# A change to a kernel

A Trainium2 kernel in Tile for eight cores. Each change is traced through the code before it is run; then its result is given, and at the end why.

## The inputs

From the reference program:

~~~python
kernel_name = 'mk_flamingo_gated_d1_seqx_r8_20ba4e'
~~~

The reference program's inputs, by name, type and shape, before any split over the cores:

~~~text
x: bfloat16 [1, 1024, 128]
ctx_768: bfloat16 [1, 6404, 96]
g_xattn: bfloat16 [1]
g_ffn: bfloat16 [1]
L0_xattn_Wq: bfloat16 [128, 128]
L0_xattn_bq: bfloat16 [128]
L0_xattn_Wk: bfloat16 [96, 128]
L0_xattn_bk: bfloat16 [128]
L0_xattn_Wv: bfloat16 [96, 128]
L0_xattn_bv: bfloat16 [128]
L0_ffn_W1: bfloat16 [8, 128, 512]
L0_ffn_b1: bfloat16 [8, 512]
L0_ffn_W2: bfloat16 [8, 512, 128]
L0_ffn_b2: bfloat16 [8, 128]
L0_ffn_Wr: bfloat16 [128, 8]
L0_ffn_br: bfloat16 [8]
~~~

## The kernel

This version passes the check below.

~~~python
from concourse import bass, mybir
from concourse.masks import make_identity
F32 = mybir.dt.float32
BF16 = mybir.dt.bfloat16
I32 = mybir.dt.int32
L_MIN, L_MAX = 1e-15, 1e15
ACT = mybir.ActivationFunctionType
ALU = mybir.AluOpType
AX = mybir.AxisListType
ET = mybir.EngineType
def input_shard_spec():
    return {"x": (None, ("core_a", "core_b", "hbm"), None)}
def kernel(tc, ins, outs):
    nc = tc.nc
    x, ctx = ins["x"], ins["ctx_768"]
    out = outs[0]
    D, T, E, H = 128, 96, 8, 512
    sizes = [4, 8, 4, 8, 8, 8, 8, 3]
    first = [sum(sizes[:g]) for g in range(len(sizes))]
    SH, SH0 = 4, 16
    shared = (3, 4, 5, 6)
    groups = [list(range(4 * g, 4 * g + 4)) for g in range(4)]
    groups += [[SH0 + 4 * r + 2 * k + c for r in range(4 * h, 4 * h + 4) for c in range(2)] for h in range(2) for k in range(2)]
    groups += [[48, 49, 50]]
    G = len(groups)
    scale = 128.0 ** -0.5
    act, dve, pe, pool, sp = nc.scalar, nc.vector, nc.tensor, nc.gpsimd, nc.sync
    with tc.sbuf_pool(name="sb", bufs=1) as sb, tc.psum_pool(name="P", bufs=1) as P:
        halves = [sb.tile([128, 4, 128], BF16, name="every%d" % h) for h in range(2)]
        ctxT_sh = [sb.tile([T, 8, 2, 128], BF16, name="ctxT_sh%d" % k) for k in range(2)]
        cc_ctx = tc.collective(replica_groups=[list(range(8))], shared_outs=[t[:] for t in ctxT_sh + halves], sems=4)
        cc = cc_ctx.__enter__()
        cnt = [0]
        def bank(b, shape, dt, n="t"):
            cnt[0] += 1
            nm = "%s_%d" % (n, cnt[0])
            return P.tile(shape, dt, offset=2048 * b, name=nm, tag=nm)
        def S(shape, dt, n):
            return sb.tile(shape, dt, name=n, tag=n)
        with tc.manual_schedule(engines={ET.PE, ET.Activation, ET.DVE, ET.Pool, ET.SP}):
            x_bf = S([128, D], BF16, "x_bf")
            wq = S([128, 128], BF16, "wq")
            wk = S([96, 128], BF16, "wk")
            bq = S([128, 1], BF16, "bq")
            wv = S([98, 129], BF16, "wv")
            gg = S([128, 2], BF16, "gg")
            w1 = S([128, E, H], BF16, "w1")
            w2 = S([128, E, 4 * 128], BF16, "w2")
            warm = S([128, 512], BF16, "warm")
            dve.memset(warm[:], 0.0)
            dve.memset(wv[:, 128:129], 0.0)
            dve.memset(wv[96:98, 0:128], 0.0)
            dve.memset(wv[96:98, 128:129], 1.0)
            dve.memset(wv[96:97, 128:129], 0.0)
            c_view = ctx[0, 0:6400, :].rearrange("(p n) d -> p (n d)", p=128)
            c_nat = {}
            def c_nat_tile(g):
                n = min(50, first[g] + sizes[g]) - first[g]
                if g not in c_nat:
                    c_nat[g] = S([128, n * T], BF16, "c_nat%d" % g)
                return c_nat[g]
            def load_ctx(g):
                t = c_nat_tile(g)
                sp.dma_start(out=t[:], in_=c_view[:, first[g] * T:first[g] * T + t.shape[1]])
            act.preload_act_table_set("natural_log_exp_and_others")
            pid = act.partition_id()
            own = S([128, 2, 2 * T], BF16, "own")
            act.dma_start(out=own[:].rearrange("p k f -> p (k f)"), in_=c_view[:, bass.ds(pid * (SH * T) + SH0 * T, SH * T)])
            sp.dma_start(out=x_bf[:], in_=x[0])
            sp.dma_start(out=wq[:], in_=ins["L0_xattn_Wq"][:, :])
            sp.dma_start(out=wk[:], in_=ins["L0_xattn_Wk"][:, :])
            for g in (0, 1, 2, 7, 3):
                load_ctx(g)
            made = {}
            ones_b = S([128, 128], BF16, "ones_b")
            pool.memset(ones_b[:], 1.0)
            rtp = S([128, 128], BF16, "rtp")
            pool.memset(rtp[:], 0.0)
            b1T = S([128, 4, 2], F32, "b1T")
            yo = S([128, D], BF16, "yo")
            def S2(shape, dt, n):
                if n not in made:
                    made[n] = S(shape, dt, n)
                return made[n]
            pool.dma_start(out=bq[:], in_=ins["L0_xattn_bq"].rearrange("(p o) -> p o", o=1))
            id_b = S([128, 128], BF16, "id_b")
            make_identity(nc, id_b[:])
            c_aug = [S([128, n, T + 2], BF16, "c_aug%d" % g) for g, n in enumerate(sizes)]
            pool.memset(c_aug[7][:, 2, :], 0.0)
            pool.memset(c_aug[7][0:4, 2, T:T + 2], 1.0)
            pool.dma_start(out=c_aug[7][0:4, 2, 0:T], in_=ctx[0, 6400:6404, :])
            wr = S([128, 8], BF16, "wr")
            br = S([128, 8], BF16, "br")
            b1 = S([128, H], BF16, "b1")
            dve.memset(b1[:], 0.0)
            b2 = S([128, 128], BF16, "b2")
            dve.memset(b2[:], 0.0)
            pool.dma_start(out=wr[:], in_=ins["L0_ffn_Wr"][:, :])
            pool.dma_start(out=b1[0:8, :], in_=ins["L0_ffn_b1"][:, :])
            eps = S([128, 1], F32, "eps")
            dve.memset(eps[:], 1e-5)
            thv = S([98, 1], F32, "thv")
            dve.memset(thv[:], 1.0)
            for g in range(8):
                n = min(sizes[g], 50 - first[g])
                dve.memset(c_aug[g][:, 0:n, T:T + 2], 1.0)
            def warmup(b, k, n=512):
                t = bank(b, [128, 512], F32, "warm")
                for _ in range(k):
                    pe.matmul(t[:, 0:n], warm[:, 0:128], warm[:, 0:n], start=True, stop=True)
            def mean_of(src, tag, p):
                st = S([p, 6], F32, "st" + tag)
                dve.bn_stats(st[:], src)
                mv = S([p, 2], F32, "mv" + tag)
                dve.bn_aggr(mv[:], st[:])
                return mv
            flat = [t[:].rearrange("p r c k -> p (r c k)") for t in ctxT_sh]
            ctxT = [flat[g % 2][:, (g - 4) // 2 * 1024:(g - 4) // 2 * 1024 + 1024] if 4 <= g < 8 else S([96, len(groups[g]) * 128], BF16, "ctxT%d" % g)[:] for g in range(G)]
            send = [S([T, 2, 128], BF16, "send%d" % k) for k in range(2)]
            def home(n):
                k = max(k for k in range(8) if first[k] <= n)
                return k, n - first[k]
            def transp(g, b, copy, part=slice(0, 4)):
                p = bank(b, [96, 4, 128], BF16, "pt")
                ns = groups[g][part]
                for i, n in enumerate(ns):
                    k, j = home(n)
                    src = c_aug[7][:, 2, 0:T] if n == 50 else c_nat[k][:, j * T:(j + 1) * T]
                    pe.transpose(p[:, i, :], src, id_b[:])
                i = 128 * (part.start or 0)
                copy(ctxT[g][:, i:i + 128 * len(ns)], p[:, 0:len(ns), :].rearrange("p n k -> p (n k)"))
            def values(g, i):
                k, j = home(groups[g][i])
                return c_aug[k][:, j, :]
            mv1 = mean_of(x_bf[:], "1", 128)
            rs1 = S([128, 1], F32, "rs1")
            act.activation(rs1[:], mv1[:, 1:2], ACT.Ln, bias=eps[:])
            act.activation(rs1[:], rs1[:], ACT.Exp, scale=-0.5)
            warmup(2, 5)
            pw = bank(4, [128, 128], BF16)
            pe.transpose(pw[:], wq[:], id_b[:])
            wqT = S([128, 128], BF16, "wqT")
            dve.tensor_copy(wqT[:], pw[:])
            pw2 = bank(5, [128, 96], BF16)
            pe.transpose(pw2[:], wk[:], id_b[0:96, 0:96])
            wkT = S([128, 96], BF16, "wkT")
            dve.tensor_copy(wkT[:], pw2[:])
            warmup(7, 3, 128)
            xn = S([128, D], BF16, "xn")
            dve.tensor_scalar(xn[:], x_bf[:], mv1[:, 0:1], rs1[:], op0=ALU.subtract, op1=ALU.mult)
            pa = bank(4, [128, 96], F32)
            pe.matmul(pa[:], wqT[:], wkT[:], start=True, stop=True)
            am = S([128, 96], BF16, "am")
            act.activation(am[:], pa[:], ACT.Copy, scale=scale)
            def send_own(k):
                p = bank(3 - k, [T, 2, 128], BF16, "psend")
                for n in range(2):
                    pe.transpose(p[:, n, :], own[:, k, n * T:(n + 1) * T], id_b[:])
                dve.tensor_copy(send[k][:], p[:])
                inc = cc.remote_dma_broadcast_einops(ctxT_sh[k][:], send[k][:], remote_sem=cc.sems[2 + k], repeat="R p c f -> S p R c f")
                cc.wait_inc(cc.sems[2 + k], inc, acquire=[ctxT_sh[k][:]])
            def aug(g, eng=dve):
                n = min(sizes[g], 50 - first[g])
                eng.tensor_copy(c_aug[g][:, 0:n, 0:T], c_nat[g][:].rearrange("p (n d) -> p n d", d=T))
            send_own(0)
            px = bank(6, [128, 128], BF16)
            pe.transpose(px[:], xn[:], id_b[:])
            xnT = S([128, 128], BF16, "xnT")
            act.copy(xnT[:].rearrange("d (b a) -> d b a", b=8), px[:].rearrange("d (a b) -> d b a", b=8))
            send_own(1)
            pc = bank(5, [96, 1], F32)
            pe.matmul(pc[:], wkT[:], bq[:], start=True, stop=True)
            cb = S([96, 1], F32, "cb")
            act.activation(cb[:], pc[:], ACT.Copy, scale=scale)
            transp(0, 0, act.copy, slice(0, 2))
            pq = bank(6, [96, 128], F32)
            pe.matmul(pq[:], am[:], xnT[:], start=True, stop=True)
            qp = S([96, 128], BF16, "qp")
            dve.tensor_scalar(qp[:], pq[:], cb[:], None, op0=ALU.add)
            for g in shared[1:]:
                pool.memset(c_nat_tile(g)[0:1, 0:1], 0.0)
                load_ctx(g)
            sp.dma_start(out=wv[0:96, 0:128], in_=ins["L0_xattn_Wv"][:, :])
            sp.dma_start(out=wv[96:97, 0:128], in_=ins["L0_xattn_bv"].rearrange("(o d) -> o d", o=1))
            x_p = S([128, D], BF16, "x_p")
            sp.dma_start(out=x_p[:], in_=x[0].rearrange("(a b) d -> b a d", b=8))
            for h in range(2):
                e = slice(4 * h, 4 * h + 4)
                sp.dma_start(out=w1[:, e, :], in_=ins["L0_ffn_W1"][e].rearrange("e d h -> d e h"))
            for h in range(2):
                e = slice(4 * h, 4 * h + 4)
                sp.dma_start(out=w2[:, e, :], in_=ins["L0_ffn_W2"][e].rearrange("e (p c) d -> p e (c d)", c=4))
            aug(0, pool)
            aug(1, pool)
            pool.dma_start(out=gg[:, 0:1], in_=ins["g_xattn"].rearrange("(o d) -> o d", o=1).to_broadcast((128, 1)))
            pool.dma_start(out=gg[:, 1:2], in_=ins["g_ffn"].rearrange("(o d) -> o d", o=1).to_broadcast((128, 1)))
            pool.dma_start(out=br[:], in_=ins["L0_ffn_br"].rearrange("(o d) -> o d", o=1).to_broadcast((128, 8)))
            pool.dma_start(out=b2[0:8, :], in_=ins["L0_ffn_b2"][:, :])
            aug(3, pool)
            aug(7, pool)
            transp(0, 1, act.copy, slice(2, 4))
            transp(1, 7, dve.tensor_copy)
            o = bank(6, [98, 128], F32, "o")
            pts = [S([128, len(c), 128], BF16, "pts%d" % g) for g, c in enumerate(groups)]
            def pv(g):
                for n in range(len(groups[g])):
                    pe.matmul(o[:], values(g, n), pts[g][:, n, :], start=(g == 0 and n == 0), stop=(g == G - 1 and n == len(groups[g]) - 1))
            th = S([128, 2], F32, "th")
            sbank = [2, 3, 4, 5, 2, 4, 0, 2, 4]
            def scores(g):
                m = len(groups[g])
                ps = bank(sbank[g], [128, 8 if m > 4 else 4, 128], F32, "ps")
                for n in range(m):
                    pe.matmul(ps[:, n, :], ctxT[g][:, n * 128:(n + 1) * 128], qp[:], start=True, stop=True)
                act.activation(pts[g][:], ps[:, 0:m, :], ACT.Exp)
            for g in range(G - 1):
                scores(g)
                if g < 3:
                    transp((2, 3, 8)[g], (0, 1, 7)[g], dve.tensor_copy)
                if 3 <= g < 7:
                    aug((2, 4, 5, 6)[g - 3])
                if g == G - 2:
                    scores(G - 1)
                if g > 1:
                    pv(g - 2)
                if g == 6:
                    wv_c = S([98, 130], BF16, "wv_c")
                    mv_w = mean_of(wv[:, 0:128], "w", 98)
                    dve.tensor_scalar(wv_c[:, 0:128], wv[:, 0:128], mv_w[:, 0:1], None, op0=ALU.subtract)
                    dve.tensor_copy(wv_c[:, 128:129], wv[:, 128:129])
                    dve.tensor_copy(wv_c[:, 129:130], mv_w[:, 0:1])
                    mv_x = mean_of(x_p[:], "x", 128)
                    x_c = S([128, D], F32, "x_c")
                    dve.tensor_scalar(x_c[:], x_p[:], mv_x[:, 0:1], None, op0=ALU.subtract)
                    act.activation(th[:], gg[:], ACT.Exp, scale=2.0)
                    dve.tensor_scalar(th[:], th[:], 1.0, None, op0=ALU.add)
                    dve.reciprocal(th[:], th[:])
                    dve.tensor_scalar(th[:], th[:], -2.0, 1.0, op0=ALU.mult, op1=ALU.add)
                    dve.tensor_copy(thv[0:97], th[0:97, 0:1])
                    wr_f = S([128, 8], F32, "wr_f")
                    dve.tensor_copy(wr_f[:], wr[:])
                    br_f = S([128, 8], F32, "br_f")
                    dve.tensor_copy(br_f[:], br[:])
                    id_f = S([128, 128], F32, "id_f")
                    dve.tensor_copy(id_f[:], id_b[:])
            pv(G - 3)
            pv(G - 2)
            pv(G - 1)
            def finish(o, check):
                yb = [None] * 8
                hb = [None] * 8
                hbank = [2, 3, 4, 5, 0, 1, 2, 4]
                ybank = [6, 7]
                order = [0, 1, 2, 3, 6, 7, 4, 5]
                def prefill_h(e):
                    hb[e] = bank(hbank[e], [128, 4, 128], F32, "h")
                    for c in range(4):
                        pe.matmul(hb[e][:, c, :], b1[:, c::4], id_b[:, e:e + 1].to_broadcast((128, 128)), start=(c == 0), stop=False)
                def prefill_h5(k, b):
                    h5[k] = bank(b, [128, 2, 128], F32, "h")
                    for c in range(2):
                        pe.matmul(h5[k][:, c, :], b1[:, 2 * k + c::4], id_b[:, 5:6].to_broadcast((128, 128)), start=(c == 0), stop=False)
                oT = S2([98, 128], BF16, "oT")
                dve.tensor_scalar(oT[:], o[:], thv[:], None, op0=ALU.mult)
                flag = None
                if check:
                    lc = S([98, 128], F32, "lc")
                    nbad = S([98, 1], F32, "nbad")
                    dve.tensor_scalar(lc[96:98, :], o[96:98, :], L_MIN, L_MAX, op0=ALU.max, op1=ALU.min)
                prefill_h(4)
                h5 = [None, None]
                prefill_h5(0, 1)
                pat = bank(7, [128, 130], F32)
                pe.matmul(pat[:], oT[:], wv_c[:], start=True, stop=True)
                x2c = S2([128, D], F32, "x2c")
                dve.scalar_tensor_tensor(x2c[:], x_c[:], pat[:, 128:129], pat[:, 0:128], op0=ALU.mult, op1=ALU.add)
                eps_l = S2([128, 1], F32, "eps_l")
                dve.tensor_scalar(eps_l[:], pat[:, 128:129], pat[:, 128:129], 1e-5, op0=ALU.mult, op1=ALU.mult)
                rc = S2([128, 1], F32, "rc")
                dve.reciprocal(rc[:], pat[:, 128:129])
                m2 = S2([128, 1], F32, "m2")
                dve.scalar_tensor_tensor(m2[:], pat[:, 129:130], rc[:], mv_x[:, 0:1], op0=ALU.mult, op1=ALU.add)
                sq = S2([128, D], F32, "sq")
                ss = S2([128, 1], F32, "ss")
                act.activation(sq[:], x2c[:], ACT.Square, accum_out=ss[:])
                rs2 = S2([128, 1], F32, "rs2")
                act.activation(rs2[:], ss[:], ACT.Ln, scale=1.0 / 128, bias=eps_l[:])
                prefill_h(0)
                prefill_h(1)
                if check:
                    pb = bank(4, [128, 4, 128], BF16)
                    for c in range(4):
                        pe.transpose(pb[:, c, :], b1[:, c::4], id_b[:])
                px2 = bank(5, [128, 128], F32)
                pe.transpose(px2[:], x2c[:], id_f[:])
                x2T = S2([128, 128], F32, "x2T")
                act.activation(rs2[:], rs2[:], ACT.Exp, scale=-0.5)
                act.copy(x2T[:], px2[:])
                if check:
                    dve.scalar_tensor_tensor(lc[96:98, :], lc[96:98, :], 1.0, o[96:98, :], op0=ALU.mult, op1=ALU.not_equal, accum_out=nbad[96:98, :])
                    dve.tensor_copy(b1T[:], pb[:, :, 6:8])
                xn2 = S2([128, D], BF16, "xn2")
                dve.tensor_scalar(xn2[:], x2c[:], rs2[:], None, op0=ALU.mult)
                x2 = S2([128, D], F32, "x2")
                dve.tensor_scalar(x2[:], x2c[:], rc[:], m2[:], op0=ALU.mult, op1=ALU.add)
                prefill_h(2)
                px3 = bank(6, [128, 128], BF16)
                pe.transpose(px3[:], xn2[:], id_b[:])
                plg = bank(7, [128, 8], F32)
                pe.matmul(plg[:], x2T[:], wr_f[:], start=True, stop=True)
                prefill_h(3)
                if check:
                    _, flag = nc.values_load_multi_w_load_instructions(nbad[96:97, 0:1].bitcast(I32), engines=(ET.PE, ET.Activation, ET.DVE), skip_runtime_bounds_check_because="any nonzero bit pattern takes the branch")
                    flag = flag[0]
                xT = S2([128, 128], BF16, "xT")
                dve.tensor_copy(xT[:], px3[:])
                lgs = S2([128, 8], F32, "lgs")
                dve.scalar_tensor_tensor(lgs[:], plg[:], rs2[:], br_f[:], op0=ALU.mult, op1=ALU.add)
                top = S2([128, 8], F32, "top")
                dve.max(top[:], lgs[:])
                lgm = S2([128, 8], F32, "lgm")
                dve.tensor_scalar(lgm[:], lgs[:], top[:, 0:1], None, op0=ALU.subtract)
                hs = [S2([128, 4, 128], BF16, "hs%d" % e) for e in range(E)]
                def l1(e):
                    if e == 7:
                        prefill_h(e)
                    if e == 6:
                        hb[e] = bank(hbank[e], [128, 4, 128], F32, "h")
                    for c in range(4):
                        pe.matmul(hb[e][:, c, :], w1[:, e, c::4], xT[:], start=(e == 6), stop=(c == 3 or e == 6))
                def relu(e, eng, c=slice(0, 4)):
                    if eng is act:
                        act.activation(hs[e][:, c, :], hb[e][:, c, :], ACT.Relu)
                    else:
                        dve.tensor_scalar(hs[e][:, c, :], hb[e][:, c, :], 0.0, None, op0=ALU.max)
                def relu_b(e, eng, cs):
                    for c in cs:
                        b = b1T[:, c, e - 6:e - 5]
                        if eng is act:
                            act.activation(hs[e][:, c, :], hb[e][:, c, :], ACT.Relu, bias=b)
                        else:
                            dve.tensor_scalar(hs[e][:, c, :], hb[e][:, c, :], b, 0.0, op0=ALU.add, op1=ALU.max)
                rt = S2([128, 8], F32, "rt")
                sm = S2([128, 1], F32, "sm")
                ya = S2([128, D], F32, "ya")
                def l2(e):
                    yb[e] = bank({5: 3, 4: 2}.get(e, ybank[order.index(e) % 2]), [128, 128], F32, "y")
                    for c in range(4):
                        pe.matmul(yb[e][:], hs[e][:, c, :], w2[:, e, c * 128:(c + 1) * 128], start=(c == 0), stop=(c == 3))
                def comb(e, dst, add):
                    dve.scalar_tensor_tensor(dst[:], yb[e][:], rt[:, e:e + 1], add[:], op0=ALU.mult, op1=ALU.add)
                l1(0)
                relu(0, act)
                act.activation(lgm[:], lgm[:], ACT.Exp)
                l1(1)
                relu(1, act)
                l1(2)
                relu(2, dve)
                dve.scalar_tensor_tensor(rt[:], lgs[:], top[:, 1:2], lgm[:], op0=ALU.is_ge, op1=ALU.mult, accum_out=sm[:])
                dve.reciprocal(sm[:], sm[:])
                dve.tensor_scalar(rt[:], rt[:], sm[:], th[:, 1:2], op0=ALU.mult, op1=ALU.mult)
                (pool if check else dve).tensor_copy(rtp[:, 0:8], rt[:])
                l1(3)
                relu(3, act)
                l2(0)
                comb(0, ya, x2)
                l1(6)
                relu_b(6, act, range(4))
                l2(1)
                comb(1, ya, ya)
                l1(7)
                relu(7, act)
                prt = bank(3, [128, 128], BF16)
                pe.transpose(prt[:], rtp[:], id_b[:])
                rtT = S2([128, 128], BF16, "rtT")
                dve.tensor_copy(rtT[:], prt[:])
                l2(2)
                comb(2, ya, ya)
                l1(4)
                relu(4, act)
                pb2 = bank(3, [128, 128], F32)
                pe.matmul(pb2[:], rtT[:], b2[:], start=True, stop=True)
                dve.tensor_add(ya[:], ya[:], pb2[:])
                l2(3)
                comb(3, ya, ya)
                prefill_h5(1, 5)
                for k in range(2):
                    for c in range(2):
                        pe.matmul(h5[k][:, c, :], w1[:, 5, 2 * k + c::4], xT[:], start=False, stop=(c == 1))
                act.activation(hs[5][:, 0:2, :], h5[0][:], ACT.Relu)
                act.activation(hs[5][:, 2:4, :], h5[1][:], ACT.Relu)
                l2(6)
                comb(6, ya, ya)
                l2(7)
                comb(7, ya, ya)
                l2(4)
                comb(4, ya, ya)
                l2(5)
                comb(5, yo, ya)
                return flag
            flag = finish(o, True)
            with tc.If(flag != 0):
                mx = S([128, G], F32, "mx")
                for g in range(G):
                    nk = len(groups[g]) * 128 if g < G - 1 else 260
                    p = bank(2 * (g % 2), [128, 1024], F32, "S")
                    for c in range(0, nk, 512):
                        d = min(c + 512, nk)
                        pe.matmul(p[:, c:d], qp[:], ctxT[g][:, c:d], start=True, stop=True)
                    dve.reduce_max(mx[:, g:g + 1], p[:, 0:nk], axis=AX.X)
                negm = S([128, 1], F32, "negm")
                dve.tensor_reduce(negm[:], mx[:], axis=AX.X, op=ALU.max, negate=True)
                dm = S([128, 128], BF16, "dm")
                dve.tensor_scalar(dm[:], id_b[:], negm[:], None, op0=ALU.mult)
                o2 = bank(6, [98, 128], F32, "o")
                for g in range(G):
                    p = bank(2 * (g % 2), [128, 8, 128], F32, "ps")
                    for n in range(len(groups[g])):
                        pe.matmul(p[:, n, :], ones_b[:], dm[:], start=True, stop=False)
                        pe.matmul(p[:, n, :], ctxT[g][:, n * 128:(n + 1) * 128], qp[:], start=False, stop=True)
                    act.activation(pts[g][:], p[:, 0:len(groups[g]), :], ACT.Exp)
                    for n in range(len(groups[g])):
                        pe.matmul(o2[:], values(g, n), pts[g][:, n, :], start=(g == 0 and n == 0), stop=(g == G - 1 and n == len(groups[g]) - 1))
                finish(o2, False)
        incs = [
            cc.remote_dma_broadcast_einops(halves[h][:], yo[64 * h:64 * h + 64, :], remote_sem=cc.sems[h], repeat="R (b a) f -> S (R a) b f", sizes={"a": 16})
            for h in range(2)
        ]
        for h in range(2):
            cc.wait_inc(cc.sems[h], incs[h], acquire=[halves[h][:]])
        cc_ctx.__exit__(None, None, None)
        rows = out[0].rearrange("(p b) d -> p b d", b=8)
        for h in range(2):
            sp.dma_start(out=rows[:, 4 * h:4 * h + 4, :], in_=halves[h][:])
~~~

## The check

Each version is built for the chip and then run in the instruction-level simulator with its race detector on. The run must end, and the outputs must be finite and agree with the reference within bounds. A version can fail by a data race, a semaphore race, a deadlock, NaN or inf, wrong values, a read of memory that it has not written, or a refusal by the build. The simulator fills memory that was never written with NaN and refuses most reads of bytes that still belong to an earlier tile. Tile gives a tile its slot at its first write; tiles of one tag take their slots in the order in which the code first writes them, while other ready work may be reordered; a deadlock over slots is found when the kernel is built. The race detector takes semaphore waits and drains, with what follows from them, as order. Queue order serves between TensorE's matmuls and transposes, except in the row-tile case below; on another engine it does not order a compute instruction's write after an earlier compute instruction's read, whatever the distance. It also counts as data races, when nothing orders them, two engines on one PSUM bank and 32-partition quadrant, reads included; two matmuls from different row tiles of one tiling mode into one bank and quadrant; and two Pool instructions in which different Q7 cores both read or both write the same 16 partitions, the cores being counted from each operand's start partition. A wait on an engine's compute instruction covers its earlier compute instructions. Most reads of SBUF or PSUM bytes last written under another tensor's name are refused, padding included.

## Change 1, to the kernel above

~~~diff
--- before.py
+++ after.py
@@ -276,6 +276,11 @@
                 dve.scalar_tensor_tensor(x2c[:], x_c[:], pat[:, 128:129], pat[:, 0:128], op0=ALU.mult, op1=ALU.add)
                 eps_l = S2([128, 1], F32, "eps_l")
                 dve.tensor_scalar(eps_l[:], pat[:, 128:129], pat[:, 128:129], 1e-5, op0=ALU.mult, op1=ALU.mult)
+                if check:
+                    pb = bank(4, [128, 4, 128], BF16)
+                    for c in range(4):
+                        pe.transpose(pb[:, c, :], b1[:, c::4], id_b[:])
+                    dve.tensor_copy(b1T[:], pb[:, :, 6:8])
                 rc = S2([128, 1], F32, "rc")
                 dve.reciprocal(rc[:], pat[:, 128:129])
                 m2 = S2([128, 1], F32, "m2")
@@ -287,39 +292,31 @@
                 act.activation(rs2[:], ss[:], ACT.Ln, scale=1.0 / 128, bias=eps_l[:])
                 prefill_h(0)
                 prefill_h(1)
-                if check:
-                    pb = bank(4, [128, 4, 128], BF16)
-                    for c in range(4):
-                        pe.transpose(pb[:, c, :], b1[:, c::4], id_b[:])
                 px2 = bank(5, [128, 128], F32)
                 pe.transpose(px2[:], x2c[:], id_f[:])
                 x2T = S2([128, 128], F32, "x2T")
                 act.activation(rs2[:], rs2[:], ACT.Exp, scale=-0.5)
-                act.copy(x2T[:], px2[:])
                 if check:
                     dve.scalar_tensor_tensor(lc[96:98, :], lc[96:98, :], 1.0, o[96:98, :], op0=ALU.mult, op1=ALU.not_equal, accum_out=nbad[96:98, :])
-                    dve.tensor_copy(b1T[:], pb[:, :, 6:8])
+                dve.tensor_copy(x2T[:], px2[:])
                 xn2 = S2([128, D], BF16, "xn2")
                 dve.tensor_scalar(xn2[:], x2c[:], rs2[:], None, op0=ALU.mult)
-                x2 = S2([128, D], F32, "x2")
-                dve.tensor_scalar(x2[:], x2c[:], rc[:], m2[:], op0=ALU.mult, op1=ALU.add)
                 prefill_h(2)
+                plg = bank(7, [128, 8], F32)
+                pe.matmul(plg[:], x2T[:], wr_f[:], start=True, stop=True)
                 px3 = bank(6, [128, 128], BF16)
                 pe.transpose(px3[:], xn2[:], id_b[:])
-                plg = bank(7, [128, 8], F32)
-                pe.matmul(plg[:], x2T[:], wr_f[:], start=True, stop=True)
                 prefill_h(3)
-                if check:
-                    _, flag = nc.values_load_multi_w_load_instructions(nbad[96:97, 0:1].bitcast(I32), engines=(ET.PE, ET.Activation, ET.DVE), skip_runtime_bounds_check_because="any nonzero bit pattern takes the branch")
-                    flag = flag[0]
+                lgs = S2([128, 8], F32, "lgs")
+                dve.scalar_tensor_tensor(lgs[:], plg[:], rs2[:], br_f[:], op0=ALU.mult, op1=ALU.add)
                 xT = S2([128, 128], BF16, "xT")
                 dve.tensor_copy(xT[:], px3[:])
-                lgs = S2([128, 8], F32, "lgs")
-                dve.scalar_tensor_tensor(lgs[:], plg[:], rs2[:], br_f[:], op0=ALU.mult, op1=ALU.add)
                 top = S2([128, 8], F32, "top")
                 dve.max(top[:], lgs[:])
                 lgm = S2([128, 8], F32, "lgm")
                 dve.tensor_scalar(lgm[:], lgs[:], top[:, 0:1], None, op0=ALU.subtract)
+                x2 = S2([128, D], F32, "x2")
+                dve.tensor_scalar(x2[:], x2c[:], rc[:], m2[:], op0=ALU.mult, op1=ALU.add)
                 hs = [S2([128, 4, 128], BF16, "hs%d" % e) for e in range(E)]
                 def l1(e):
                     if e == 7:
@@ -343,44 +340,45 @@
                 rt = S2([128, 8], F32, "rt")
                 sm = S2([128, 1], F32, "sm")
                 ya = S2([128, D], F32, "ya")
+                yb_acc = S2([128, D], F32, "yb")
                 def l2(e):
                     yb[e] = bank({5: 3, 4: 2}.get(e, ybank[order.index(e) % 2]), [128, 128], F32, "y")
                     for c in range(4):
                         pe.matmul(yb[e][:], hs[e][:, c, :], w2[:, e, c * 128:(c + 1) * 128], start=(c == 0), stop=(c == 3))
                 def comb(e, dst, add):
                     dve.scalar_tensor_tensor(dst[:], yb[e][:], rt[:, e:e + 1], add[:], op0=ALU.mult, op1=ALU.add)
+                act.activation(lgm[:], lgm[:], ACT.Exp)
                 l1(0)
                 relu(0, act)
-                act.activation(lgm[:], lgm[:], ACT.Exp)
-                l1(1)
-                relu(1, act)
-                l1(2)
-                relu(2, dve)
                 dve.scalar_tensor_tensor(rt[:], lgs[:], top[:, 1:2], lgm[:], op0=ALU.is_ge, op1=ALU.mult, accum_out=sm[:])
                 dve.reciprocal(sm[:], sm[:])
                 dve.tensor_scalar(rt[:], rt[:], sm[:], th[:, 1:2], op0=ALU.mult, op1=ALU.mult)
                 (pool if check else dve).tensor_copy(rtp[:, 0:8], rt[:])
+                l1(1)
+                relu(1, act)
+                l1(2)
+                relu(2, act)
                 l1(3)
-                relu(3, act)
                 l2(0)
                 comb(0, ya, x2)
+                relu(3, dve)
                 l1(6)
                 relu_b(6, act, range(4))
                 l2(1)
-                comb(1, ya, ya)
-                l1(7)
-                relu(7, act)
+                dve.tensor_scalar(yb_acc[:], yb[1][:], rt[:, 1:2], None, op0=ALU.mult)
                 prt = bank(3, [128, 128], BF16)
                 pe.transpose(prt[:], rtp[:], id_b[:])
                 rtT = S2([128, 128], BF16, "rtT")
                 dve.tensor_copy(rtT[:], prt[:])
+                l1(7)
+                relu(7, act)
                 l2(2)
                 comb(2, ya, ya)
+                pb2 = bank(3, [128, 128], F32)
+                pe.matmul(pb2[:], rtT[:], b2[:], start=True, stop=True)
+                dve.tensor_add(yb_acc[:], yb_acc[:], pb2[:])
                 l1(4)
                 relu(4, act)
-                pb2 = bank(3, [128, 128], F32)
-                pe.matmul(pb2[:], rtT[:], b2[:], start=True, stop=True)
-                dve.tensor_add(ya[:], ya[:], pb2[:])
                 l2(3)
                 comb(3, ya, ya)
                 prefill_h5(1, 5)
@@ -390,13 +388,17 @@
                 act.activation(hs[5][:, 0:2, :], h5[0][:], ACT.Relu)
                 act.activation(hs[5][:, 2:4, :], h5[1][:], ACT.Relu)
                 l2(6)
-                comb(6, ya, ya)
+                comb(6, yb_acc, yb_acc)
                 l2(7)
                 comb(7, ya, ya)
                 l2(4)
-                comb(4, ya, ya)
+                comb(4, yb_acc, yb_acc)
                 l2(5)
-                comb(5, yo, ya)
+                comb(5, ya, ya)
+                dve.tensor_add(yo[:], ya[:], yb_acc[:])
+                if check:
+                    _, flag = nc.values_load_multi_w_load_instructions(nbad[96:97, 0:1].bitcast(I32), engines=(ET.PE, ET.Activation, ET.DVE), skip_runtime_bounds_check_because="any nonzero bit pattern takes the branch")
+                    flag = flag[0]
                 return flag
             flag = finish(o, True)
             with tc.If(flag != 0):
~~~

### Trace

1. The hunks in order.
 - Hunk 1 puts `pb` (bank 4) and its copy to `b1T` right after `eps_l`.
 - Hunk 2 deletes the old `pb` block. It moves the `x2T` copy from act to dve, puts `plg` (bank 7) before `px3` (bank 6), puts `lgs` before `xT`, moves `x2` after `lgm`, and removes the flag load from this place.
 - Hunk 3 adds `yb_acc` ([128,128] F32, tag "yb") and puts the `lgm` Exp before `l1(0)`. It hoists the `rt`/`rtp` work, moves relu 2 to act and relu 3 to dve, moves `prt` and `pb2` (both bank 3) earlier, and splits the sum.
 - Hunk 4 spreads combs 6, 7, 4 and 5 over two accumulators, adds `dve.tensor_add(yo[:], ya[:], yb_acc[:])`, and loads the flag last.

2. Is bank 4 free for the early `pb`? `sbank[8] = 4` with m = 3 gives a four-slot tile, exactly 2048 bytes. `scores(8)` is issued at g = 7, and act reads it into `pts[8]`. `pv(G - 1)` and `oT` depend on that read, and `pat` depends on `oT`. `sbank[5] = 4` spans banks 4 and 5 and was read earlier. The intervening `prefill_h(4)` uses bank 0, `prefill_h5(0, 1)` bank 1 and `pat` bank 7. The new tile is 4*128*2 = 1024 bytes in one bank. Its next user is `prefill_h(2)`, traced after the copy to `b1T`, so tracked dependencies order the pair.

3. Are the operands of that copy legal and written? `b1` is zeroed by dve, rows 0 to 7 are then loaded by DMA, and `id_b` is complete. The transposes write bf16 at unit step with even runs of 128. The dve read takes bf16 elements 6 and 7 of each block, byte offset 12, which is element aligned, and writes F32 into SBUF. `b1T` is [128,4,2], the same shape. `relu_b(6)` reads column `e - 6` = 0 after this write. Closed.

4. Can `x2T` on dve break the `px2` bank? `px2` is bank 5, [128,128] F32. The move reads PSUM and writes SBUF F32, legal for VectorE. `prefill_h(3)` next claims bank 5 and is traced after the copy. The act `rs2` Exp no longer sits ahead of the copy; `xn2` reads `rs2` on dve across engines, a plain tracked read after write.

5. Does `plg` before `px3` hit live data? Bank 7 held `pat`, whose readers are `x2c`, `eps_l`, `rc` and `m2`, all traced before `plg`. Bank 6 holds `o`, whose last reader is the `not_equal` instruction producing `nbad`, still above `px3`. `lgs` reads `plg`, `rs2` and `br_f`; `xT` reads `px3`. Neither reads the other's result, so their swap preserves values.

6. Is `x2` late for anyone? It reads `x2c`, `rc` and `m2`, none rewritten between. Its first reader is `comb(0, ya, x2)`, well below. Closed.

7. Are the hidden-layer banks still disjoint in time? hbank is 2, 3, 4, 5, 0, 1, 2, 4.
 - e = 0: prefilled in bank 2, relu 0 on act, then `l1(6)` takes bank 2 with start=True.
 - e = 1: bank 3, relu 1 on act, then `prt` takes bank 3. `rtT` reads `prt` before `pb2` takes the bank, and the `pb2` add precedes `l2(5)`, which uses bank 3.
 - e = 2: bank 4, relu 2 on act, traced before `l1(7)` prefills bank 4.
 - e = 3: bank 5, relu 3 on dve after comb 0, still before `prefill_h5(1, 5)`.
 - `l2(4)` takes bank 2 after `relu_b(6)`.
 No start matmul enters a prefilled bank between its prefill and its `l1`: bank 4's `pb` and bank 5's `px2` both precede their prefills. The Trainium skill's PSUM page says `first_mm` clears the bits of the whole bank in the written quadrants; in `l1(6)` each slice starts and stops alone, so the other slices' data remain.

8. Are the output banks right? Indices in `order` give e0 bank 6, e1 bank 7, e2 bank 6, e3 bank 7, e6 bank 6, e7 bank 7. `l2(2)` reuses bank 6 after comb 0 read it. `l2(3)` reuses bank 7 after the `tensor_scalar` into `yb_acc` read `yb[1]`. `l2(6)` follows comb 2 and `l2(7)` follows comb 3. `l2(3)` reads `hs[3]`, which dve wrote earlier.

9. Is every term summed once? `ya` takes x2, 0, 2, 3, 7, 5. `yb_acc` takes 1, the b2 term, 6, 4. The union is all eight experts, the bias and the residual. `yb_acc` is fully written by `tensor_scalar` before its first read, in both calls of `finish`. `rt` is complete before comb 0. The final add writes bf16 once. Growth is 512 bytes per partition, small. The tag "yb" meets no other SBUF tag; bank names carry "y_" and a number.

10. Does the hoisted gating chain cycle? Act's Exp of `lgm` needs only dve's `lgm`, and `lgs` and `top` precede it. The pool copy to `rtp` needs `rt`, and PE's `prt` needs that copy. Every wait points to an instruction earlier in the text, and each engine keeps text order, so no cycle can form. In the second call dve writes `rtp`, after the pool write and PE's read of the first, both tracked.

11. Could the moved flag load read wrong bytes or miss an engine? `nbad[96:98]` is written by dve above, and nothing rewrites it. PE, Activation and DVE load it, the engines of the `tc.If` body; `finish(o2, False)` uses dve rather than pool for `rtp`. The load precedes `return flag`, so `flag` is bound before `tc.If(flag != 0)`. The branch overwrites `yo` after the first call's write, and the broadcasts follow the branch.

12. Weighing: no fault was found. The riskiest new access is `pb` in bank 4 ahead of `prefill_h(2)`, with the reuse of bank 3 by `prt` and `pb2` next. The `b1T` copy and the `rtT` copy, each traced before the next owner, close them. The forecast is a pass, with a small reserve for the builder's treatment of the relocated flag load.

Verdict before the run: it passes the check (chance of passing: 90 in 100).

### Result

The version passed the check.

## Why change 1 passed

A near version deadlocked:

~~~text
concourse.bass_interp.DeadlockException: Deadlock detected!
Tile t_36_520 (needed by I-521, InstMatmult from kernel.py::307) is waiting for a slot of tag 't_36' (without tag= or offset=, a tile's tag is its name) of pool 'P' (bufs=1); live tiles on the bytes of that tag's free slots: o_14_285.
If tiles on the same bytes must be live at the same time, give one of them other bytes, for example with offset= or a larger ring window.
Core 0, ins I-523, InstMatmult from kernel.py::258 deadlocked waiting for instruction I-521, InstMatmult from kernel.py::307 to start in instruction I-523
[cut]
~~~

From that version to this one:

~~~diff
--- before.py
+++ after.py
@@ -277,4 +277,9 @@
                 eps_l = S2([128, 1], F32, "eps_l")
                 dve.tensor_scalar(eps_l[:], pat[:, 128:129], pat[:, 128:129], 1e-5, op0=ALU.mult, op1=ALU.mult)
+                if check:
+                    pb = bank(4, [128, 4, 128], BF16)
+                    for c in range(4):
+                        pe.transpose(pb[:, c, :], b1[:, c::4], id_b[:])
+                    dve.tensor_copy(b1T[:], pb[:, :, 6:8])
                 rc = S2([128, 1], F32, "rc")
                 dve.reciprocal(rc[:], pat[:, 128:129])
@@ -288,8 +293,4 @@
                 prefill_h(0)
                 prefill_h(1)
-                if check:
-                    pb = bank(4, [128, 4, 128], BF16)
-                    for c in range(4):
-                        pe.transpose(pb[:, c, :], b1[:, c::4], id_b[:])
                 px2 = bank(5, [128, 128], F32)
                 pe.transpose(px2[:], x2c[:], id_f[:])
@@ -297,5 +298,5 @@
                 act.activation(rs2[:], rs2[:], ACT.Exp, scale=-0.5)
                 if check:
-                    dve.tensor_copy(b1T[:], pb[:, :, 6:8])
+                    dve.scalar_tensor_tensor(lc[96:98, :], lc[96:98, :], 1.0, o[96:98, :], op0=ALU.mult, op1=ALU.not_equal, accum_out=nbad[96:98, :])
                 dve.tensor_copy(x2T[:], px2[:])
                 xn2 = S2([128, D], BF16, "xn2")
@@ -317,6 +318,4 @@
                 x2 = S2([128, D], F32, "x2")
                 dve.tensor_scalar(x2[:], x2c[:], rc[:], m2[:], op0=ALU.mult, op1=ALU.add)
-                if check:
-                    dve.scalar_tensor_tensor(lc[96:98, :], lc[96:98, :], 1.0, o[96:98, :], op0=ALU.mult, op1=ALU.not_equal, accum_out=nbad[96:98, :])
                 hs = [S2([128, 4, 128], BF16, "hs%d" % e) for e in range(E)]
                 def l1(e):
~~~

The place that could most easily break is PSUM bank 6. `px3 = bank(6, [128, 128], BF16)` takes the bytes of `o`, and with manual scheduling each engine keeps its text order. Tile gives `px3` its slot only when `o` has no reader left. Here the last reader, the `dve.scalar_tensor_tensor` with `ALU.not_equal` that writes `nbad`, stands before the `x2T` copy, so before `plg`, `lgs` and `xT`.

In the near version it stood after `x2`, so behind `lgs` and `xT` in dve's order. `xT` reads `px3`, whose transpose needs the bytes of `o`; `o` is held by a reader queued behind `xT` on dve. That closes a cycle. The message agrees: tile `t_36_520` waits for a slot while `o_14_285` is live. It does not name `px3`, but counting from the hunk headers puts `pe.transpose(px3[:], xn2[:], id_b[:])` at line 307 of the near version and the matmul of `prefill_h` at line 258, so I-523 is a matmul of `prefill_h(3)`, queued on PE behind that transpose. The message states that a tile waits while an earlier tile on its bytes is live; that `o` stays live until its last reader is what the two orders of the `not_equal` instruction show.

The move of `pb` is not needed for this: its bank 4 is clear of `o`.

On a chip. No chip run of this version is shown, and a pass in the simulator leaves that open.

The trace in hindsight. Step 5 decided it: the last reader of `o` is "still above `px3`". In the near version that reader stood below `px3` and below `xT`.

Step 10's "Every wait points to an instruction earlier in the text" is true of this version, but the step argues it from data dependencies alone. Slot waits are the class it leaves out, and for `px3` the statement holds only through step 5.

To carry over. When instructions are reordered under a manual schedule with PSUM tiles at fixed offsets, check that the old tile's last reader stands, on its engine, before any instruction that depends on the new tile on the same bytes.
